# A change to a kernel

A Trainium2 kernel in Tile for eight cores. Each change is traced through the code before it is run; then its result is given, and at the end why.

## The inputs

From the reference program:

~~~python
kernel_name = 'mk_metaformer_d1_conv_nchw256_r4_f57372'
_drawn_inputs = setup_float32
def setup_float32(seed: int=0):
    np.random.seed(seed)
    _w = jnp.asarray
    def _rec_inputs():
        import jax
        import jax.numpy as jnp
        _gk = jax.random.key(0)
        x = -7.109e-05 + 0.9999 * jax.random.normal(jax.random.fold_in(_gk, 1), (16, 64, 32, 32), jnp.float32)
        return x
    x = _rec_inputs()
    def _L0_conv_setup():
        import jax, jax.numpy as jnp
        import numpy as np
        B, C, H, W_ = (16, 64, 32, 32)
        key = jax.random.key(0)
        k1, k2 = jax.random.split(key)
        x = jax.random.normal(k1, (B, C, H, W_), dtype=jnp.float32)
        Wm = jax.random.normal(k2, (C, C), dtype=jnp.float32) * (1.0 / np.sqrt(C))
        b = jnp.zeros((C,), dtype=jnp.float32)
        return {'x': x, 'W': Wm, 'b': b}
    _L0_conv_all = _L0_conv_setup()
    _L0_conv_in = {k: v for k, v in _L0_conv_all.items() if k in ('W', 'b')}
    del _L0_conv_all
    def _L0_ffn_setup():
        import math
        import jax, jax.numpy as jnp
        import numpy as np
        CAPACITY_FACTOR = 1.25
        key = jax.random.key(0)
        ks = jax.random.split(key, 5)
        B, L, D, F, E = (8, 2048, 64, 256, 8)
        h = jax.random.normal(ks[0], (B, L, D), dtype=jnp.float32)
        gate_w = jax.random.normal(ks[1], (D, E), dtype=jnp.float32) * 0.02
        gate_b = jnp.zeros((E,), dtype=jnp.float32)
        w1 = jax.random.normal(ks[2], (E, D, F), dtype=jnp.float32) * (1.0 / math.sqrt(D))
        b1 = jnp.zeros((E, F), dtype=jnp.float32)
        w2 = jax.random.normal(ks[3], (E, F, D), dtype=jnp.float32) * (1.0 / math.sqrt(F))
        b2 = jnp.zeros((E, D), dtype=jnp.float32)
        return {'h': h, 'gate_w': gate_w, 'gate_b': gate_b, 'w1': w1, 'b1': b1, 'w2': w2, 'b2': b2}
    _L0_ffn_all = _L0_ffn_setup()
    _L0_ffn_in = {k: v for k, v in _L0_ffn_all.items() if k in ('gate_w', 'gate_b', 'w1', 'b1', 'w2', 'b2')}
    del _L0_ffn_all
    return {'x': x, 'L0_conv_W': _L0_conv_in['W'], 'L0_conv_b': _L0_conv_in['b'], 'L0_ffn_gate_w': _L0_ffn_in['gate_w'], 'L0_ffn_gate_b': _L0_ffn_in['gate_b'], 'L0_ffn_w1': _L0_ffn_in['w1'], 'L0_ffn_b1': _L0_ffn_in['b1'], 'L0_ffn_w2': _L0_ffn_in['w2'], 'L0_ffn_b2': _L0_ffn_in['b2']}
def setup_float32(seed=0):
    import zlib
    import numpy as np
    out = dict(_drawn_inputs(seed))
    spreads = {'L0_conv_b': (0.0, 0.529),
     'L0_ffn_gate_b': (0.0, 0.1),
     'L0_ffn_b1': (0.0, 0.8),
     'L0_ffn_b2': (0.0, 0.8)}
    factors = {}
    for name, (base, spread) in spreads.items():
        noise = np.random.default_rng([zlib.crc32(name.encode()), seed]).standard_normal(out[name].shape)
        drawn = base * np.exp(spread * noise) if base else spread * noise
        out[name] = jnp.asarray(drawn.astype(out[name].dtype))
    for name, factor in factors.items():
        out[name] = (out[name] * factor).astype(out[name].dtype)
    return out
def setup_inputs():
    return {k: jnp.asarray(v).astype(jnp.bfloat16) for k, v in setup_float32(0).items()}
~~~

## The kernel

This version passes the check below.

~~~python
import numpy as np
import ml_dtypes
from concourse import mybir, bass
from concourse.libnrt import (
    PhysicalAddress,
    get_dma_mask_from_physical,
    logical_to_physical_core_id,
)
CAP = 2560.0
def input_shard_spec():
    return {"x": (("core_a", "core_b", "hbm"), None, None, None)}
def _consts():
    I64 = np.eye(64)
    J64 = np.ones((64, 64))
    C = I64 - J64 / 64.0
    Z = np.zeros((64, 64))
    cm = np.block([[C, Z], [Z, C]])
    dup0 = np.block([[C, C], [Z, Z]])
    dup1 = np.block([[Z, Z], [C, C]])
    blk = np.block([[J64, Z], [Z, J64]]) / 64.0
    ident = np.eye(128)
    p = np.arange(128)
    tri = (p[:, None] < p[None, :]).astype(np.float64)
    e = p % 8
    s = (p // 8 % 2) * 8 + p // 16
    trs = ((s[:, None] < s[None, :]) & (e[:, None] == e[None, :])).astype(np.float64)
    etot = (e[:, None] == np.arange(8)[None, :]).astype(np.float64)
    blk2 = np.zeros((128, 2))
    blk2[:64, 0] = 1 / 64.0
    blk2[64:, 1] = 1 / 64.0
    bm16 = np.zeros((128, 16))
    bm16[:64, :8] = 1
    bm16[64:, 8:] = 1
    sums = np.block([[Z, I64, Z], [Z, I64, Z]])
    sel = np.zeros((128, 2, 4, 128))
    for b in range(2):
        for j in range(4):
            for l in range(2):
                sel[b * 8 + 2 * j + l, b, j, l * 64:(l + 1) * 64] = 1.0
    sel = sel.reshape(128, 1024)
    ramp = np.tile(np.arange(8, 0, -1)[None, :], (128, 1))
    ones = np.ones((128, 1))
    dI = np.concatenate([I64, I64], axis=0)
    a = np.concatenate([cm, dI, blk2, bm16, blk, ident, ramp, ones], axis=1)
    b = np.concatenate([dup0, dup1, tri, trs, etot, sums, sel], axis=1)
    bf = ml_dtypes.bfloat16
    return a.astype(bf), b.astype(bf)
def kernel(tc, ins, outs):
    nc = tc.nc
    bf = mybir.dt.bfloat16
    f32 = mybir.dt.float32
    ALU = mybir.AluOpType
    ACT = mybir.ActivationFunctionType
    AX = mybir.AxisListType
    V, S, G, T = nc.vector, nc.scalar, nc.gpsimd, nc.tensor
    ca_np, cb_np = _consts()
    ca_d = nc.inline_tensor(ca_np, name="ca")
    cb_d = nc.inline_tensor(cb_np, name="cb")
    lt = np.zeros((8, 64), np.float32)
    for r in range(8):
        lt[r, : 8 * r] = 1.0
    lt_d = nc.inline_tensor(lt, name="lt")
    with (
        tc.sbuf_pool(name="sbuf", bufs=1) as sb,
        tc.psum_pool(name="ps", bufs=1) as pp,
        tc.tile_pool(name="dr", bufs=1, space=bass.MemoryType.DRAM) as dr,
    ):
        def tl(name, shape, dt=bf):
            return sb.tile(shape, dt, name=name)
        cnt = [0]
        def bank(b, shape, dt=f32):
            cnt[0] += 1
            return pp.tile(shape, dt, name=f"b{b}_{cnt[0]}", offset=b * 2048)
        ENG = mybir.EngineType
        with tc.manual_schedule(engines={ENG.PE, ENG.Activation, ENG.DVE, ENG.Pool}):
            _body(tc, ins, outs, tl, bank, dr, ca_d, cb_d, lt_d, ca_np.shape[1], cb_np.shape[1])
def _body(tc, ins, outs, tl, bank, dr, ca_d, cb_d, lt_d, NA, NB):
    nc = tc.nc
    bf = mybir.dt.bfloat16
    f32 = mybir.dt.float32
    ALU = mybir.AluOpType
    ACT = mybir.ActivationFunctionType
    AX = mybir.AxisListType
    V, S, G, T = nc.vector, nc.scalar, nc.gpsimd, nc.tensor
    HS = (0, 1)
    def mm(out, lhsT, rhs, start=True, stop=True):
        T.matmul(out, lhsT, rhs, start=start, stop=stop)
    def tt(out, in0, in1, op):
        V.tensor_tensor(out=out, in0=in0, in1=in1, op=op)
    xsrc = ins["x"][:, :, :, :].rearrange("b c h w -> (b c) (h w)")
    x = [tl(f"x{h}", [128, 512]) for h in HS]
    NC = 210
    ca = tl("ca_sb", [128, NA - NC])
    cmt = tl("cmt", [128, NC])
    cb = tl("cb_sb", [128, NB])
    wg = tl("wg", [64, 73])
    gbb = tl("gbb", [128, 8])
    b1p = tl("b1p", [128, 512])
    b2p = tl("b2p", [128, 128])
    oti = [tl(f"oti{h}", [128, 512]) for h in HS]
    w1 = tl("w1", [128, 4, 256])
    w2 = tl("w2", [128, 2, 8, 64])
    ltm = tl("ltm", [1, 64], f32)
    land = [tl(f"land{q}", [128, 8, 256]) for q in range(5)]
    W, gw = ins["L0_conv_W"], ins["L0_ffn_gate_w"]
    cbv = ins["L0_conv_b"][:].rearrange("(c o) -> c o", o=1)
    b1, b2 = ins["L0_ffn_b1"], ins["L0_ffn_b2"]
    nc.sync.dma_start(out=cmt[:], in_=ca_d[:, 0:NC])
    nc.scalar.dma_start(out=x[0][:], in_=xsrc[:, 0:512])
    S.preload_act_table_set("natural_log_exp_and_others")
    nc.gpsimd.dma_start(out=wg[:, 64:65], in_=cbv)
    nc.sync.dma_start(out=wg[:, 0:64], in_=W[:, :])
    nc.gpsimd.dma_start(out=wg[:, 65:73], in_=gw[:, :])
    nc.sync.dma_start(out=x[1][:], in_=xsrc[:, 512:1024])
    nc.gpsimd.dma_start(out=gbb[:], in_=ins["L0_ffn_gate_b"][:].rearrange("(o e) -> o e", o=1).broadcast_to([128, 8]))
    nc.sync.dma_start(out=ca[:], in_=ca_d[:, NC:NA])
    nc.sync.dma_start(out=cb[:], in_=cb_d[:, :])
    G.memset(oti[0][:], 0.0)
    G.memset(b1p[:], 0.0)
    G.memset(b2p[:], 0.0)
    G.memset(oti[1][:], 0.0)
    nc.sync.dma_start(out=w1[:], in_=ins["L0_ffn_w1"][:, :, :].rearrange("(j l) c f -> (l c) j f", l=2))
    for b in range(2):
        nc.sync.dma_start(out=b1p[16 + 8 * b:24 + 8 * b, 256 * b:256 * b + 256], in_=b1[:, :])
    for k in range(2):
        nc.sync.dma_start(out=w2[:, k], in_=ins["L0_ffn_w2"][:, k * 128:(k + 1) * 128, :].rearrange("e f d -> f e d"))
    for b in range(2):
        nc.sync.dma_start(out=b2p[16 + 8 * b:24 + 8 * b, 64 * b:64 * b + 64], in_=b2[:, :])
    pid = nc.sync.partition_id()
    nc.sync.dma_start(out=ltm[:], in_=lt_d[bass.ds(pid, 1), :])
    otd = [dr.tile([2, 16, 256], bf, name=f"otd{h}") for h in HS]
    def cutter(t):
        o = [0]
        def cut(n):
            a = t[:, o[0]:o[0] + n]
            o[0] += n
            return a
        return cut
    cut = cutter(cmt)
    cm, dI, blk2, bm16 = [cut(n) for n in (128, 64, 2, 16)]
    cut = cutter(ca)
    blk, ident, ramp, ones1 = [cut(n) for n in (128, 128, 8, 1)]
    cut = cutter(cb)
    dup0, dup1, tri, trs, etot, sums, sel = [cut(n) for n in (128, 128, 128, 128, 8, 192, 1024)]
    dup = cb[:, 0:256]
    e6 = tl("e6", [128, 1], f32)
    V.memset(e6[:], 1e-6)
    e5 = tl("e5", [128, 1], f32)
    V.memset(e5[:], 1e-5)
    onesf = tl("onesf", [1, 128], f32)
    V.memset(onesf[:], 1.0)
    cmf = tl("cmf", [128, 128], f32)
    PH = [slice(64 * b, 64 * b + 64) for b in range(2)]
    XC = [bank(h, [128, 512]) for h in HS]
    sq = [tl(f"sq{h}", [128, 512]) for h in HS]
    xb = [tl(f"xb{h}", [128, 512]) for h in HS]
    xr = bank(5, [128, 64])
    dW = bank(6, [128, 64])
    nbp = bank(4, [128, 1])
    gwp = bank(7, [128, 8])
    for b in range(2):
        mm(xr[PH[b]], x[0][PH[b], 0:1].broadcast_to([64, 64]), cm[PH[b], PH[b]])
    for b in range(2):
        mm(dW[PH[b]], dI[0:64], wg[:, 0:64])
    mm(XC[0][:], cm, x[0][:])
    for b in range(2):
        mm(nbp[PH[b]], dI[0:64], wg[:, 64:65])
    for b in range(2):
        mm(gwp[PH[b]], cm[0:64, 0:64], wg[:, 65:73])
    mm(XC[1][:], cm, x[1][:])
    Ws = tl("Ws", [128, 64], f32)
    V.tensor_copy(out=Ws[:], in_=dW[:])
    zj = tl("zj", [128, 2, 64], f32)
    gs = tl("gs", [128, 5], f32)
    vz, zn, rs0, eg, g = [gs[:, k:k + 1] for k in range(5)]
    S.activation(zj[:, 0], xr[:], ACT.Square, scale=0.125, accum_out=vz)
    V.scalar_tensor_tensor(out=zj[:, 1], in0=xr[:], scalar=-1.0, in1=Ws[:], op0=ALU.mult, op1=ALU.mult, accum_out=zn)
    lz = tl("lz", [128, 1], f32)
    nb = tl("nb", [128, 1], f32)
    eg1 = tl("eg1", [128, 1], f32)
    V.tensor_scalar(out=nb[:], in0=nbp[:], scalar1=-1.0, scalar2=None, op0=ALU.mult)
    S.activation(lz[:], vz, ACT.Ln, bias=e6[:])
    S.activation(rs0, lz[:], ACT.Exp, scale=-0.5)
    S.activation(sq[0][:], XC[0][:], ACT.Square)
    S.activation(eg, zn, ACT.Exp, scale=rs0, bias=nb[:])
    S.activation(sq[1][:], XC[1][:], ACT.Square)
    gwc = tl("gwc", [128, 18], f32)
    gwh = tl("gwh", [128, 2, 16])
    gbf = tl("gbf", [128, 8], f32)
    V.tensor_copy(out=gwc[:, 16:18], in_=blk2)
    b2e = lambda a: a.rearrange("p (b e) -> p b e", b=2)
    tt(b2e(gwc[:, 0:16]), gwp[:].unsqueeze(1).broadcast_to([128, 2, 8]), b2e(bm16), ALU.mult)
    V.tensor_copy(out=cmf[:], in_=cm)
    V.tensor_scalar(out=eg1[:], in0=eg, scalar1=1.0, scalar2=None, op0=ALU.add)
    V.reciprocal(out=g, in_=eg1[:])
    GQ = tl("GQ", [128, 18], f32)
    V.tensor_scalar(out=GQ[:], in0=gwc[:], scalar1=g, scalar2=None, op0=ALU.mult)
    V.tensor_copy(out=gwh[:, 0], in_=gwc[:, 0:16])
    tt(gwh[:, 1], gwc[:, 0:16], gwh[:, 0], ALU.subtract)
    rsq = tl("rsq", [128, 4])
    V.tensor_scalar(out=rsq[:, 0:2], in0=GQ[:, 16:18], scalar1=2.0, scalar2=None, op0=ALU.mult)
    V.tensor_scalar(out=rsq[:, 2:4], in0=GQ[:, 16:18], scalar1=g, scalar2=None, op0=ALU.mult)
    xtile = lambda t: x[t // 4][:, (t % 4) * 128:(t % 4 + 1) * 128]
    stile = lambda t: sq[t // 4][:, (t % 4) * 128:(t % 4 + 1) * 128]
    qp = bank(5, [128, 18])
    mm(qp[:], cmf[:], GQ[:])
    TE = bank(4, [128, 8, 18])
    for t in range(8):
        mm(TE[:, t, 0:16], xtile(t), gwh[:, 0], True, False)
        mm(TE[:, t, 0:16], xtile(t), gwh[:, 1], False, True)
        mm(TE[:, t, 16:18], stile(t), blk2)
    gqh = tl("gqh", [128, 2, 18])
    V.tensor_copy(out=gqh[:, 0], in_=qp[:])
    tt(gqh[:, 1], qp[:], gqh[:, 0], ALU.subtract)
    TL = bank(6, [128, 8, 22])
    for t in range(8):
        mm(TL[:, t, 0:18], xtile(t), gqh[:, 0], True, False)
        mm(TL[:, t, 0:18], xtile(t), gqh[:, 1], False, True)
        mm(TL[:, t, 18:22], stile(t), rsq[:])
    VB = [bank(2 + h, [128, 512]) for h in HS]
    for h in HS:
        mm(VB[h][:], blk, sq[h][:])
    sm = lambda n: tl(n, [128, 8, 2], f32)
    lv, cc1, ss1, lv2, r2, sq2 = [sm(n) for n in ("lv", "cc1", "ss1", "lv2", "r2", "sq2")]
    RR = tl("RR", [128, 8, 3, 2], f32)
    W6 = tl("W6", [128, 8, 3, 2], f32)
    hm2 = lambda n, dt=f32: [tl(f"{n}{h}", [128, 4, 2], dt) for h in HS]
    mx, pr, gm = hm2("mx"), hm2("pr"), hm2("gm", bf)
    s8 = lambda n, dt=f32: [tl(f"{n}{h}", [128, 4, 2, 8], dt) for h in HS]
    L, E_ = s8("L"), s8("E")
    Gm = s8("Gm", bf)
    OO = [tl(f"OO{h}", [128, 4, 32]) for h in HS]
    OH = tl("OH", [128, 8, 16])
    bc = lambda a: a.unsqueeze(3).broadcast_to([128, 4, 2, 8])
    f16 = lambda a: a.rearrange("p t b e -> p (t b) e")
    f2 = lambda a: a.rearrange("p t k b -> p t (k b)")
    ts = lambda h: slice(4 * h, 4 * h + 4)
    lnv = [tl(f"lnv{h}", [128, 512], f32) for h in HS]
    Rb = [tl(f"Rb{h}", [128, 512]) for h in HS]
    t1 = [tl(f"t1{h}", [128, 512]) for h in HS]
    S.activation(lv[:], TE[:, :, 16:18], ACT.Ln, bias=e6[:])
    S.activation(RR[:, :, 0:2], lv[:].unsqueeze(2).broadcast_to([128, 8, 2, 2]), ACT.Exp, scale=-0.5)
    S.activation(RR[:, :, 2], lv[:], ACT.Exp, scale=-1.0)
    for h in HS:
        V.tensor_copy(out=xb[h][:], in_=XC[h][:])
    S.activation(lnv[0][:], VB[0][:], ACT.Ln, bias=e6[:])
    S.activation(Rb[0][:], lnv[0][:], ACT.Exp, scale=-0.5)
    gdup = tl("gdup", [128, 256])
    V.tensor_scalar(out=gdup[:], in0=dup, scalar1=g, scalar2=None, op0=ALU.mult)
    V.tensor_copy(out=gbf[:], in_=gbb[:])
    tt(f2(W6[:]), TL[:, :, 16:22], f2(RR[:]), ALU.mult)
    for h in HS:
        tt(L[h][:], TL[:, ts(h), 0:16].rearrange("p t (b e) -> p t b e", b=2), bc(RR[:, ts(h), 0]), ALU.mult)
        if h == 0:
            tt(cc1[:], W6[:, :, 0], W6[:, :, 0], ALU.mult)
            tt(ss1[:], W6[:, :, 1], W6[:, :, 2], ALU.add)
    tt(cc1[:], TE[:, :, 16:18], cc1[:], ALU.subtract)
    tt(L[0][:], TE[:, ts(0), 0:16].rearrange("p t (b e) -> p t b e", b=2), L[0][:], ALU.add)
    tt(ss1[:], ss1[:], cc1[:], ALU.add)
    tt(L[1][:], TE[:, ts(1), 0:16].rearrange("p t (b e) -> p t b e", b=2), L[1][:], ALU.add)
    S.activation(lv2[:], ss1[:], ACT.Ln, bias=e5[:])
    S.activation(r2[:], lv2[:], ACT.Exp, scale=-0.5)
    S.activation(sq2[:], lv2[:], ACT.Exp, scale=0.5)
    ov = lambda h, k: OO[h][:, :, 16 * k:16 * k + 16].rearrange("p t (b e) -> p t b e", b=2)
    def route(h):
        tt(L[h][:], L[h][:], bc(r2[:, ts(h)]), ALU.mult)
        tt(f16(L[h][:]), f16(L[h][:]), gbf[:].unsqueeze(1).broadcast_to([128, 8, 8]), ALU.add)
        V.tensor_reduce(out=mx[h][:], in_=L[h][:], axis=AX.X, op=ALU.max)
        yield
        tt(L[h][:], L[h][:], bc(mx[h][:]), ALU.subtract)
        V.scalar_tensor_tensor(out=f16(Gm[h][:]), in0=f16(L[h][:]), scalar=0.0, in1=ramp.unsqueeze(1).broadcast_to([128, 8, 8]), op0=ALU.is_ge, op1=ALU.mult)
        V.tensor_reduce(out=gm[h][:], in_=Gm[h][:], axis=AX.X, op=ALU.max)
        tt(ov(h, 0), Gm[h][:], bc(gm[h][:]), ALU.is_equal)
        tt(ov(h, 1), ov(h, 0), bc(sq2[:, ts(h)]), ALU.mult)
        V.tensor_copy(out=OH[:, ts(h)], in_=OO[h][:, :, 0:16])
        S.activation(E_[h][:], L[h][:], ACT.Exp)
        yield
    S.activation(lnv[1][:], VB[1][:], ACT.Ln, bias=e6[:])
    S.activation(Rb[1][:], lnv[1][:], ACT.Exp, scale=-0.5)
    G.tensor_tensor(out=t1[1][:], in0=xb[1][:], in1=Rb[1][:], op=ALU.mult)
    tt(t1[0][:], xb[0][:], Rb[0][:], ALU.mult)
    route0, route1 = route(0), route(1)
    hdt = [tl(f"hd{h}", [128, 2, 2, 256]) for h in HS]
    hd = [hdt[q // 2][:, q % 2].rearrange("p b t -> p (b t)") for q in range(4)]
    qs = lambda q: slice((q % 2) * 256, (q % 2) * 256 + 256)
    HB = (2, 3, 1, 7)
    wb = bank(5, [128, 512])
    def warm(n):
        for _ in range(n):
            mm(wb[:], ident, x[0][:])
    def mkhd(h):
        hp = [bank(HB[2 * h + b], [128, 512]) for b in range(2)]
        for b in range(2):
            mm(hp[b][:], dup[:, b * 128:(b + 1) * 128], x[h][:], True, False)
        for b in range(2):
            mm(hp[b][:], gdup[:, b * 128:(b + 1) * 128], t1[h][:], False, True)
        for b in range(2):
            S.activation(hdt[h][:, :, b], hp[b][:].rearrange("p (q t) -> p q t", q=2), ACT.Copy)
    next(route0)
    mkhd(0)
    mkhd(1)
    next(route0)
    M = [tl(f"M{q}", [128, 4, 512]) for q in range(4)]
    xm = [tl(f"xm{i}", [128, 4, 512]) for i in range(2)]
    pot = bank(6, [32, 2, 512], bf)
    def mkot(h):
        for t in range(4):
            T.transpose(pot[:, h, t * 128:(t + 1) * 128], OO[h][:, t], ident)
        V.tensor_copy(out=oti[h][0:32, :], in_=pot[:, h])
        for b in range(2):
            for q in range(2):
                if h or q:
                    nc.sync.dma_start(
                        out=otd[h][q].rearrange("(l j b) t -> b j l t", l=2, b=2)[b],
                        in_=oti[h][8 * b:8 * b + 8, q * 256:(q + 1) * 256])
        for q in (2 * h, 2 * h + 1):
            if q:
                for l in range(2):
                    nc.sync.dma_start(
                        out=M[q][64 * l:64 * l + 64].rearrange("c j t -> c (j t)"),
                        in_=otd[h][q % 2, 8 * l:8 * l + 8].rearrange("r t -> (r t)").unsqueeze(0).broadcast_to([64, 2048]))
    next(route1)
    mkot(0)
    next(route1)
    OHf = OH[:].rearrange("p t k -> p (t k)")
    csb = tl("csb", [128, 1])
    csp = bank(0, [128, 1])
    csB = csb[:].broadcast_to([128, 128])
    warm(1)
    pm = [bank(2 + j, [128, 2, 256]) for j in range(4)]
    for j in range(4):
        for b in range(2):
            mm(pm[j][:, b], sel[:, (b * 4 + j) * 128:(b * 4 + j + 1) * 128], oti[0][:, 0:256])
    mm(csp[:], OHf, ones1)
    fl = lambda a: a[:].rearrange("p a b -> p (a b)")
    tt(xm[0][:, 0], fl(pm[0]), hd[0], ALU.mult)
    tp = bank(0, [128, 8])
    for j in (1, 2, 3, 0):
        S.activation(M[0][:, j], fl(pm[j]), ACT.Copy)
        if j:
            tt(xm[0][:, j], M[0][:, j], hd[0], ALU.mult)
        if j == 1:
            V.tensor_copy(out=csb[:], in_=csp[:])
            mm(tp[:], csB, etot)
    pay = tl("pay", [1, 8], f32)
    V.tensor_copy(out=pay[:], in_=tp[0:1, :])
    mkot(1)
    for h in HS:
        V.tensor_reduce(out=pr[h][:], in_=E_[h][:], axis=AX.X, op=ALU.add)
    for h in HS:
        V.reciprocal(out=pr[h][:], in_=pr[h][:])
    for h in HS:
        tt(pr[h][:], pr[h][:], r2[:, ts(h)], ALU.mult)
    hm = [[tl(f"hm{i}{f}", [128, 512]) for f in range(2)] for i in range(2)]
    ym = [[tl(f"ym{i}{b}", [128, 4, 256]) for b in range(2)] for i in range(2)]
    ys = [[tl(f"ys{i}{b}", [128, 2, 256]) for b in range(2)] for i in range(2)]
    yb = [tl(f"yb{b}", [128, 4, 256]) for b in range(2)]
    tmp = [tl(f"tmp{i}", [128, 256], f32) for i in range(2)]
    outq = [tl(f"outq{q}", [128, 256]) for q in range(5)]
    pkc = [tl(f"pkc{h}", [128, 512]) for h in HS]
    x1 = [tl(f"x1{h}", [128, 512], f32) for h in HS]
    def ffn_x(q):
        tt(xm[q % 2][:], M[q][:], hd[q].unsqueeze(1).broadcast_to([128, 4, 512]), ALU.mult)
    def ffn_a(q):
        i = q % 2
        for f in range(2):
            z = bank(f, [128, 512])
            for j in range(4):
                mm(z[:], w1[:, j, f * 128:(f + 1) * 128], xm[i][:, j], j == 0, False)
            for b in range(2):
                mm(z[:, b * 256:(b + 1) * 256], b1p[:, b * 256 + f * 128:b * 256 + (f + 1) * 128], oti[q // 2][:, qs(q)], False, b == 1)
            S.activation(hm[i][f][:], z[:], ACT.Relu)
    def ffn_b(q, b, direct=False):
        i = q % 2
        y = bank(2 + 2 * b, [128, 4, 256])
        bs = slice(b * 256, (b + 1) * 256)
        for j0 in range(2):
            for k, j in ((0, j0), (0, j0 + 2), (1, j0), (1, j0 + 2)):
                mm(y[:, j], w2[:, k, 2 * j:2 * j + 2, :].rearrange("p e d -> p (e d)"), hm[i][k][:, bs], k == 0, k == 1)
        if direct:
            tt(ym[i][b][:], y[:], M[q][:, :, bs], ALU.mult)
        else:
            S.activation(yb[b][:], y[:], ACT.Copy)
            tt(ym[i][b][:], yb[b][:], M[q][:, :, bs], ALU.mult)
        if q < 3:
            tt(ys[i][b][:], ym[i][b][:, 0:2], ym[i][b][:, 2:4], ALU.add)
            tt(ys[i][b][:, 0], ys[i][b][:, 0], ys[i][b][:, 1], ALU.add)
    def ffn_c(q):
        i = q % 2
        py = bank(7, [128, 256])
        mm(py[:], b2p[:], oti[q // 2][:, qs(q)], True, False)
        for b in range(2):
            mm(py[:], sums[:, 64 - 64 * b:192 - 64 * b], ys[i][b][:, 0], False, b == 1)
        tt(tmp[i][:], py[:], pkc[q // 2][:, qs(q)], ALU.mult)
        tt(outq[q][:], tmp[i][:], x1[q // 2][:, qs(q)], ALU.add)
    def ffn_last(b):
        q, i = 3, 1
        py = bank(7 - b, [128, 256])
        ps = slice(64 * b, 64 * b + 64)
        mm(py[:], b2p[:], oti[1][:, qs(q)], True, False)
        for j in range(4):
            mm(py[:], sums[:, 64 - 64 * b:192 - 64 * b], ym[i][b][:, j], False, j == 3)
        tt(tmp[i][ps], py[ps], pkc[1][ps, qs(q)], ALU.mult)
        tt(outq[q + b][ps], tmp[i][ps], x1[1][ps, qs(q)], ALU.add)
    ffn_a(0)
    every = tl("every", [1, 8, 8], f32)
    with tc.collective(replica_groups=[list(range(8))], shared_outs=[every[:], *[l[:] for l in land]], sems=7) as cc:
        cc.remote_dma_broadcast_einops(every[:], pay[:], remote_sem=cc.sems[0], repeat="R p f -> S p R f")
        cc.wait_inc(cc.sems[0], 16, acquire=[every[:]])
        for h in HS:
            xg = tl(f"xg{h}", [128, 512])
            V.tensor_scalar(out=xg[:], in0=t1[h][:], scalar1=g, scalar2=None, op0=ALU.mult)
            G.tensor_tensor(out=x1[h][:], in0=xg[:], in1=x[h][:], op=ALU.add)
        masked = tl("masked", [1, 8, 8], f32)
        tt(masked[:], every[:], ltm[:].rearrange("p (r e) -> p r e", r=8), ALU.mult)
        base = tl("base", [1, 8], f32)
        V.tensor_reduce(out=base[:], in_=masked[:].rearrange("p r e -> p e r"), axis=AX.X, op=ALU.add)
        rkp = bank(4, [128, 16, 8])
        rkf = rkp[:].rearrange("p s e -> p (s e)")
        mm(rkf, tri, OHf, True, False)
        mm(rkf, csB, trs, False, False)
        mm(rkp[:], onesf[:], base[:].unsqueeze(1).broadcast_to([1, 16, 8]), False, True)
        rk = tl("rk", [128, 16, 8], f32)
        pos = tl("pos", [128, 16], f32)
        tt(rk[:], rkp[:], OHf.rearrange("p (s e) -> p s e", e=8), ALU.mult)
        V.tensor_reduce(out=pos[:], in_=rk[:], axis=AX.X, op=ALU.add)
        pkx = tl("pkx", [128, 8, 2, 64])
        for h in HS:
            pk = tl(f"pk{h}", [128, 4, 2])
            V.scalar_tensor_tensor(out=pk[:], in0=pos[:].rearrange("p (t b) -> p t b", b=2)[:, ts(h)], scalar=CAP, in1=pr[h][:], op0=ALU.is_lt, op1=ALU.mult)
            G.tensor_copy(out=pkx[:, ts(h)], in_=pk[:].unsqueeze(3).broadcast_to([128, 4, 2, 64]))
        ffn_x(1)
        ffn_b(0, 0)
        ffn_b(0, 1)
        def mkpk(h):
            pkp = bank(6, [128, 512])
            for t in range(4):
                mm(pkp[:, t * 128:(t + 1) * 128], pkx[:, 4 * h + t].rearrange("p b d -> p (b d)"), ident)
            S.activation(pkc[h][:], pkp[:], ACT.Copy)
        od = outs[0][:, :, :, :].rearrange("(r b) c h w -> (b c) r (h w)", b=2)
        def ship(*parts):
            ets = [mybir.EngineType.Pool, mybir.EngineType.SP] + [mybir.EngineType.Activation] * (len(parts) > 1)
            for arm in tc.SwitchCoreId(ets, n=128):
                rank = arm.logical % 8
                phys = lambda rr: logical_to_physical_core_id(arm.logical - rank + rr, arm.node_id_4, trn_type="TRN2")
                root = phys(0)
                mask = lambda rr: get_dma_mask_from_physical(phys(rr), root)
                if rank:
                    pa = PhysicalAddress.from_phys(root, node_id=arm.node_id_4)
                    n = bin(mask(rank)).count("1")
                    for k, o in enumerate(parts):
                        ps = PS[o]
                        cc.remote_dma(land[o][ps, rank], outq[o][ps], remote_sem=cc.sems[1 + o], pid=pa.pnc, routing_id=pa.rid, dma_engine_mask=mask(rank), local_sem=cc.sems[6])
                    cc.wait_inc(cc.sems[6], n * len(parts), acquire_for_writing=[outq[o][PS[o]] for o in parts], block_collective=True)
                else:
                    tot = sum(bin(mask(rr)).count("1") for rr in range(1, 8))
                    cc.wait_entry_barrier(synchronizes=[land[o][:] for o in parts])
                    engs = (nc.sync, nc.scalar)
                    for k, o in enumerate(parts):
                        ps, cs = PS[o], CS[o]
                        engs[k].dma_start(out=od[ps, 0, cs], in_=outq[o][ps])
                    for k, o in enumerate(parts):
                        ps, cs = PS[o], CS[o]
                        cc.wait_inc(cc.sems[1 + o], tot, acquire=[land[o][ps]])
                        engs[k].dma_start(out=od[ps, 1:8, cs], in_=land[o][ps, 1:8])
        PS = [slice(0, 128)] * 3 + [slice(0, 64), slice(64, 128)]
        CS = [slice(256 * o, 256 * o + 256) for o in (0, 1, 2, 3, 3)]
        ffn_a(1)
        mkpk(0)
        ffn_x(2)
        ffn_c(0)
        ship(0)
        ffn_b(1, 0)
        ffn_b(1, 1)
        ffn_x(3)
        ffn_a(2)
        mkpk(1)
        ffn_c(1)
        ship(1)
        ffn_b(2, 0)
        ffn_b(2, 1)
        ffn_a(3)
        ffn_c(2)
        ship(2)
        ffn_b(3, 0)
        ffn_b(3, 1, True)
        ffn_last(0)
        ffn_last(1)
        ship(3, 4)
~~~

## The check

Each version is built for the chip and then run in the instruction-level simulator with its race detector on. The run must end, and the outputs must be finite and agree with the reference within bounds. A version can fail by a data race, a semaphore race, a deadlock, NaN or inf, wrong values, a read of memory that it has not written, or a refusal by the build. The simulator fills memory that was never written with NaN and refuses most reads of bytes that still belong to an earlier tile. Tile gives a tile its slot at its first write; tiles of one tag take their slots in the order in which the code first writes them, while other ready work may be reordered; a deadlock over slots is found when the kernel is built. The race detector takes semaphore waits and drains, with what follows from them, as order. Queue order serves between TensorE's matmuls and transposes, except in the row-tile case below; on another engine it does not order a compute instruction's write after an earlier compute instruction's read, whatever the distance. It also counts as data races, when nothing orders them, two engines on one PSUM bank and 32-partition quadrant, reads included; two matmuls from different row tiles of one tiling mode into one bank and quadrant; and two Pool instructions in which different Q7 cores both read or both write the same 16 partitions, the cores being counted from each operand's start partition. A wait on an engine's compute instruction covers its earlier compute instructions. Most reads of SBUF or PSUM bytes last written under another tensor's name are refused, padding included.

## Change 1, to the kernel above

~~~diff
--- before.py
+++ after.py
@@ -32,19 +32,19 @@
     bm16[:64, :8] = 1
     bm16[64:, 8:] = 1
     sums = np.block([[Z, I64, Z], [Z, I64, Z]])
-    sel = np.zeros((128, 2, 4, 128))
+    sel = np.zeros((16, 2, 4, 128))
     for b in range(2):
         for j in range(4):
             for l in range(2):
                 sel[b * 8 + 2 * j + l, b, j, l * 64:(l + 1) * 64] = 1.0
-    sel = sel.reshape(128, 1024)
+    sel = sel.reshape(16, 1024)
     ramp = np.tile(np.arange(8, 0, -1)[None, :], (128, 1))
     ones = np.ones((128, 1))
     dI = np.concatenate([I64, I64], axis=0)
-    a = np.concatenate([cm, dI, blk2, bm16, blk, ident, ramp, ones], axis=1)
-    b = np.concatenate([dup0, dup1, tri, trs, etot, sums, sel], axis=1)
+    a = np.concatenate([cm, dI, blk2, bm16, blk, ident, ramp, ones, dup0, dup1], axis=1)
+    b = np.concatenate([tri, trs, etot, sums], axis=1)
     bf = ml_dtypes.bfloat16
-    return a.astype(bf), b.astype(bf)
+    return a.astype(bf), b.astype(bf), sel.astype(bf)
 def kernel(tc, ins, outs):
     nc = tc.nc
     bf = mybir.dt.bfloat16
@@ -53,9 +53,10 @@
     ACT = mybir.ActivationFunctionType
     AX = mybir.AxisListType
     V, S, G, T = nc.vector, nc.scalar, nc.gpsimd, nc.tensor
-    ca_np, cb_np = _consts()
+    ca_np, cb_np, sel_np = _consts()
     ca_d = nc.inline_tensor(ca_np, name="ca")
     cb_d = nc.inline_tensor(cb_np, name="cb")
+    sel_d = nc.inline_tensor(sel_np, name="sel")
     lt = np.zeros((8, 64), np.float32)
     for r in range(8):
         lt[r, : 8 * r] = 1.0
@@ -73,8 +74,8 @@
             return pp.tile(shape, dt, name=f"b{b}_{cnt[0]}", offset=b * 2048)
         ENG = mybir.EngineType
         with tc.manual_schedule(engines={ENG.PE, ENG.Activation, ENG.DVE, ENG.Pool}):
-            _body(tc, ins, outs, tl, bank, dr, ca_d, cb_d, lt_d, ca_np.shape[1], cb_np.shape[1])
-def _body(tc, ins, outs, tl, bank, dr, ca_d, cb_d, lt_d, NA, NB):
+            _body(tc, ins, outs, tl, bank, pp, dr, ca_d, cb_d, sel_d, lt_d, ca_np.shape[1], cb_np.shape[1])
+def _body(tc, ins, outs, tl, bank, pp, dr, ca_d, cb_d, sel_d, lt_d, NA, NB):
     nc = tc.nc
     bf = mybir.dt.bfloat16
     f32 = mybir.dt.float32
@@ -95,7 +96,8 @@
     cb = tl("cb_sb", [128, NB])
     wg = tl("wg", [64, 73])
     gbb = tl("gbb", [128, 8])
-    b1p = tl("b1p", [128, 512])
+    b1r = tl("b1r", [8, 256])
+    sel = tl("sel_sb", [16, 1024])
     b2p = tl("b2p", [128, 128])
     oti = [tl(f"oti{h}", [128, 512]) for h in HS]
     w1 = tl("w1", [128, 4, 256])
@@ -114,18 +116,17 @@
     nc.sync.dma_start(out=x[1][:], in_=xsrc[:, 512:1024])
     nc.gpsimd.dma_start(out=gbb[:], in_=ins["L0_ffn_gate_b"][:].rearrange("(o e) -> o e", o=1).broadcast_to([128, 8]))
     nc.sync.dma_start(out=ca[:], in_=ca_d[:, NC:NA])
-    nc.sync.dma_start(out=cb[:], in_=cb_d[:, :])
     G.memset(oti[0][:], 0.0)
-    G.memset(b1p[:], 0.0)
     G.memset(b2p[:], 0.0)
     G.memset(oti[1][:], 0.0)
     nc.sync.dma_start(out=w1[:], in_=ins["L0_ffn_w1"][:, :, :].rearrange("(j l) c f -> (l c) j f", l=2))
-    for b in range(2):
-        nc.sync.dma_start(out=b1p[16 + 8 * b:24 + 8 * b, 256 * b:256 * b + 256], in_=b1[:, :])
+    nc.sync.dma_start(out=b1r[:], in_=b1[:, :])
+    nc.sync.dma_start(out=sel[:], in_=sel_d[:, :])
+    nc.sync.dma_start(out=cb[:], in_=cb_d[:, :])
     for k in range(2):
         nc.sync.dma_start(out=w2[:, k], in_=ins["L0_ffn_w2"][:, k * 128:(k + 1) * 128, :].rearrange("e f d -> f e d"))
     for b in range(2):
-        nc.sync.dma_start(out=b2p[16 + 8 * b:24 + 8 * b, 64 * b:64 * b + 64], in_=b2[:, :])
+        nc.sync.dma_start(out=b2p[32 + 8 * b:40 + 8 * b, 64 * b:64 * b + 64], in_=b2[:, :])
     pid = nc.sync.partition_id()
     nc.sync.dma_start(out=ltm[:], in_=lt_d[bass.ds(pid, 1), :])
     otd = [dr.tile([2, 16, 256], bf, name=f"otd{h}") for h in HS]
@@ -139,10 +140,9 @@
     cut = cutter(cmt)
     cm, dI, blk2, bm16 = [cut(n) for n in (128, 64, 2, 16)]
     cut = cutter(ca)
-    blk, ident, ramp, ones1 = [cut(n) for n in (128, 128, 8, 1)]
+    blk, ident, ramp, ones1, dup = [cut(n) for n in (128, 128, 8, 1, 256)]
     cut = cutter(cb)
-    dup0, dup1, tri, trs, etot, sums, sel = [cut(n) for n in (128, 128, 128, 128, 8, 192, 1024)]
-    dup = cb[:, 0:256]
+    tri, trs, etot, sums = [cut(n) for n in (128, 128, 8, 192)]
     e6 = tl("e6", [128, 1], f32)
     V.memset(e6[:], 1e-6)
     e5 = tl("e5", [128, 1], f32)
@@ -153,7 +153,6 @@
     PH = [slice(64 * b, 64 * b + 64) for b in range(2)]
     XC = [bank(h, [128, 512]) for h in HS]
     sq = [tl(f"sq{h}", [128, 512]) for h in HS]
-    xb = [tl(f"xb{h}", [128, 512]) for h in HS]
     xr = bank(5, [128, 64])
     dW = bank(6, [128, 64])
     nbp = bank(4, [128, 1])
@@ -162,28 +161,25 @@
         mm(xr[PH[b]], x[0][PH[b], 0:1].broadcast_to([64, 64]), cm[PH[b], PH[b]])
     for b in range(2):
         mm(dW[PH[b]], dI[0:64], wg[:, 0:64])
-    mm(XC[0][:], cm, x[0][:])
     for b in range(2):
         mm(nbp[PH[b]], dI[0:64], wg[:, 64:65])
     for b in range(2):
         mm(gwp[PH[b]], cm[0:64, 0:64], wg[:, 65:73])
-    mm(XC[1][:], cm, x[1][:])
+    for h in HS:
+        mm(XC[h][:], cm, x[h][:])
     Ws = tl("Ws", [128, 64], f32)
     V.tensor_copy(out=Ws[:], in_=dW[:])
     zj = tl("zj", [128, 2, 64], f32)
-    gs = tl("gs", [128, 5], f32)
-    vz, zn, rs0, eg, g = [gs[:, k:k + 1] for k in range(5)]
+    gs = tl("gs", [128, 8], f32)
+    vz, zn, rs0, eg, g, lz, nb, eg1 = [gs[:, k:k + 1] for k in range(8)]
     S.activation(zj[:, 0], xr[:], ACT.Square, scale=0.125, accum_out=vz)
+    S.activation(lz, vz, ACT.Ln, bias=e6[:])
+    S.activation(rs0, lz, ACT.Exp, scale=-0.5)
+    V.tensor_scalar(out=nb, in0=nbp[:], scalar1=-1.0, scalar2=None, op0=ALU.mult)
     V.scalar_tensor_tensor(out=zj[:, 1], in0=xr[:], scalar=-1.0, in1=Ws[:], op0=ALU.mult, op1=ALU.mult, accum_out=zn)
-    lz = tl("lz", [128, 1], f32)
-    nb = tl("nb", [128, 1], f32)
-    eg1 = tl("eg1", [128, 1], f32)
-    V.tensor_scalar(out=nb[:], in0=nbp[:], scalar1=-1.0, scalar2=None, op0=ALU.mult)
-    S.activation(lz[:], vz, ACT.Ln, bias=e6[:])
-    S.activation(rs0, lz[:], ACT.Exp, scale=-0.5)
-    S.activation(sq[0][:], XC[0][:], ACT.Square)
-    S.activation(eg, zn, ACT.Exp, scale=rs0, bias=nb[:])
-    S.activation(sq[1][:], XC[1][:], ACT.Square)
+    S.activation(eg, zn, ACT.Exp, scale=rs0, bias=nb)
+    for h in HS:
+        S.activation(sq[h][:], XC[h][:], ACT.Square)
     gwc = tl("gwc", [128, 18], f32)
     gwh = tl("gwh", [128, 2, 16])
     gbf = tl("gbf", [128, 8], f32)
@@ -191,37 +187,46 @@
     b2e = lambda a: a.rearrange("p (b e) -> p b e", b=2)
     tt(b2e(gwc[:, 0:16]), gwp[:].unsqueeze(1).broadcast_to([128, 2, 8]), b2e(bm16), ALU.mult)
     V.tensor_copy(out=cmf[:], in_=cm)
-    V.tensor_scalar(out=eg1[:], in0=eg, scalar1=1.0, scalar2=None, op0=ALU.add)
-    V.reciprocal(out=g, in_=eg1[:])
+    V.tensor_copy(out=gwh[:, 0], in_=gwc[:, 0:16])
+    tt(gwh[:, 1], gwc[:, 0:16], gwh[:, 0], ALU.subtract)
+    V.tensor_scalar(out=eg1, in0=eg, scalar1=1.0, scalar2=None, op0=ALU.add)
+    V.reciprocal(out=g, in_=eg1)
     GQ = tl("GQ", [128, 18], f32)
     V.tensor_scalar(out=GQ[:], in0=gwc[:], scalar1=g, scalar2=None, op0=ALU.mult)
-    V.tensor_copy(out=gwh[:, 0], in_=gwc[:, 0:16])
-    tt(gwh[:, 1], gwc[:, 0:16], gwh[:, 0], ALU.subtract)
     rsq = tl("rsq", [128, 4])
     V.tensor_scalar(out=rsq[:, 0:2], in0=GQ[:, 16:18], scalar1=2.0, scalar2=None, op0=ALU.mult)
     V.tensor_scalar(out=rsq[:, 2:4], in0=GQ[:, 16:18], scalar1=g, scalar2=None, op0=ALU.mult)
+    G.tensor_scalar(out=b1r[:], in0=b1r[:], scalar1=1 / 64.0, scalar2=None, op0=ALU.mult)
+    gdup = tl("gdup", [128, 256])
+    V.tensor_scalar(out=gdup[:], in0=dup, scalar1=g, scalar2=None, op0=ALU.mult)
+    V.tensor_copy(out=gbf[:], in_=gbb[:])
     xtile = lambda t: x[t // 4][:, (t % 4) * 128:(t % 4 + 1) * 128]
     stile = lambda t: sq[t // 4][:, (t % 4) * 128:(t % 4 + 1) * 128]
-    qp = bank(5, [128, 18])
-    mm(qp[:], cmf[:], GQ[:])
     TE = bank(4, [128, 8, 18])
     for t in range(8):
         mm(TE[:, t, 0:16], xtile(t), gwh[:, 0], True, False)
         mm(TE[:, t, 0:16], xtile(t), gwh[:, 1], False, True)
+    for t in range(4):
         mm(TE[:, t, 16:18], stile(t), blk2)
+    qp = bank(5, [128, 18])
+    mm(qp[:], cmf[:], GQ[:])
+    for t in range(4, 8):
+        mm(TE[:, t, 16:18], stile(t), blk2)
+    VB = [bank(2 + h, [128, 512]) for h in HS]
+    mm(VB[0][:], blk, sq[0][:])
     gqh = tl("gqh", [128, 2, 18])
     V.tensor_copy(out=gqh[:, 0], in_=qp[:])
     tt(gqh[:, 1], qp[:], gqh[:, 0], ALU.subtract)
     TL = bank(6, [128, 8, 22])
     for t in range(8):
+        mm(TL[:, t, 18:22], stile(t), rsq[:])
+    for t in range(8):
         mm(TL[:, t, 0:18], xtile(t), gqh[:, 0], True, False)
         mm(TL[:, t, 0:18], xtile(t), gqh[:, 1], False, True)
-        mm(TL[:, t, 18:22], stile(t), rsq[:])
-    VB = [bank(2 + h, [128, 512]) for h in HS]
-    for h in HS:
-        mm(VB[h][:], blk, sq[h][:])
-    sm = lambda n: tl(n, [128, 8, 2], f32)
-    lv, cc1, ss1, lv2, r2, sq2 = [sm(n) for n in ("lv", "cc1", "ss1", "lv2", "r2", "sq2")]
+    mm(VB[1][:], blk, sq[1][:])
+    sm = lambda n, dt=f32: tl(n, [128, 8, 2], dt)
+    lv, cc1, ss1, lv2, r2 = [sm(n) for n in ("lv", "cc1", "ss1", "lv2", "r2")]
+    sq2 = sm("sq2", bf)
     RR = tl("RR", [128, 8, 3, 2], f32)
     W6 = tl("W6", [128, 8, 3, 2], f32)
     hm2 = lambda n, dt=f32: [tl(f"{n}{h}", [128, 4, 2], dt) for h in HS]
@@ -241,13 +246,8 @@
     S.activation(lv[:], TE[:, :, 16:18], ACT.Ln, bias=e6[:])
     S.activation(RR[:, :, 0:2], lv[:].unsqueeze(2).broadcast_to([128, 8, 2, 2]), ACT.Exp, scale=-0.5)
     S.activation(RR[:, :, 2], lv[:], ACT.Exp, scale=-1.0)
-    for h in HS:
-        V.tensor_copy(out=xb[h][:], in_=XC[h][:])
     S.activation(lnv[0][:], VB[0][:], ACT.Ln, bias=e6[:])
     S.activation(Rb[0][:], lnv[0][:], ACT.Exp, scale=-0.5)
-    gdup = tl("gdup", [128, 256])
-    V.tensor_scalar(out=gdup[:], in0=dup, scalar1=g, scalar2=None, op0=ALU.mult)
-    V.tensor_copy(out=gbf[:], in_=gbb[:])
     tt(f2(W6[:]), TL[:, :, 16:22], f2(RR[:]), ALU.mult)
     for h in HS:
         tt(L[h][:], TL[:, ts(h), 0:16].rearrange("p t (b e) -> p t b e", b=2), bc(RR[:, ts(h), 0]), ALU.mult)
@@ -261,52 +261,63 @@
     S.activation(lv2[:], ss1[:], ACT.Ln, bias=e5[:])
     S.activation(r2[:], lv2[:], ACT.Exp, scale=-0.5)
     S.activation(sq2[:], lv2[:], ACT.Exp, scale=0.5)
-    ov = lambda h, k: OO[h][:, :, 16 * k:16 * k + 16].rearrange("p t (b e) -> p t b e", b=2)
-    def route(h):
-        tt(L[h][:], L[h][:], bc(r2[:, ts(h)]), ALU.mult)
-        tt(f16(L[h][:]), f16(L[h][:]), gbf[:].unsqueeze(1).broadcast_to([128, 8, 8]), ALU.add)
-        V.tensor_reduce(out=mx[h][:], in_=L[h][:], axis=AX.X, op=ALU.max)
-        yield
-        tt(L[h][:], L[h][:], bc(mx[h][:]), ALU.subtract)
-        V.scalar_tensor_tensor(out=f16(Gm[h][:]), in0=f16(L[h][:]), scalar=0.0, in1=ramp.unsqueeze(1).broadcast_to([128, 8, 8]), op0=ALU.is_ge, op1=ALU.mult)
-        V.tensor_reduce(out=gm[h][:], in_=Gm[h][:], axis=AX.X, op=ALU.max)
-        tt(ov(h, 0), Gm[h][:], bc(gm[h][:]), ALU.is_equal)
-        tt(ov(h, 1), ov(h, 0), bc(sq2[:, ts(h)]), ALU.mult)
-        V.tensor_copy(out=OH[:, ts(h)], in_=OO[h][:, :, 0:16])
-        S.activation(E_[h][:], L[h][:], ACT.Exp)
-        yield
     S.activation(lnv[1][:], VB[1][:], ACT.Ln, bias=e6[:])
     S.activation(Rb[1][:], lnv[1][:], ACT.Exp, scale=-0.5)
-    G.tensor_tensor(out=t1[1][:], in0=xb[1][:], in1=Rb[1][:], op=ALU.mult)
-    tt(t1[0][:], xb[0][:], Rb[0][:], ALU.mult)
-    route0, route1 = route(0), route(1)
+    tt(t1[0][:], XC[0][:], Rb[0][:], ALU.mult)
+    wc = tl("wc", [128, 4, 256])
+    def mkw(k, bk):
+        wp = bank(bk, [128, 2, 256])
+        mm(wp[:].rearrange("p j f -> p (j f)"), cm, w1[:, 2 * k:2 * k + 2].rearrange("p j f -> p (j f)"), True, False)
+        for j in range(2):
+            mm(wp[:, j], sel[0:8, (2 * k + j) * 128:(2 * k + j + 1) * 128], b1r[:], False, j == 1)
+        S.activation(wc[:, 2 * k:2 * k + 2], wp[:], ACT.Copy)
     hdt = [tl(f"hd{h}", [128, 2, 2, 256]) for h in HS]
     hd = [hdt[q // 2][:, q % 2].rearrange("p b t -> p (b t)") for q in range(4)]
     qs = lambda q: slice((q % 2) * 256, (q % 2) * 256 + 256)
-    HB = (2, 3, 1, 7)
-    wb = bank(5, [128, 512])
-    def warm(n):
-        for _ in range(n):
-            mm(wb[:], ident, x[0][:])
-    def mkhd(h):
-        hp = [bank(HB[2 * h + b], [128, 512]) for b in range(2)]
+    HB = (7, 2, 0, 3)
+    hp = [bank(HB[k], [128, 512]) for k in range(4)]
+    def hdx(h):
         for b in range(2):
-            mm(hp[b][:], dup[:, b * 128:(b + 1) * 128], x[h][:], True, False)
+            mm(hp[2 * h + b][:], dup[:, b * 128:(b + 1) * 128], x[h][:], True, False)
+    def hdg(h):
         for b in range(2):
-            mm(hp[b][:], gdup[:, b * 128:(b + 1) * 128], t1[h][:], False, True)
+            for t in range(4):
+                mm(hp[2 * h + b][:, t * 128:(t + 1) * 128], sq2[:, 4 * h + t, b:b + 1].broadcast_to([128, 128]), ident, False, False)
+            mm(hp[2 * h + b][:], gdup[:, b * 128:(b + 1) * 128], t1[h][:], False, True)
+    def hde(h):
         for b in range(2):
-            S.activation(hdt[h][:, :, b], hp[b][:].rearrange("p (q t) -> p q t", q=2), ACT.Copy)
-    next(route0)
-    mkhd(0)
-    mkhd(1)
-    next(route0)
+            S.activation(hdt[h][:, :, b], hp[2 * h + b][:].rearrange("p (q t) -> p q t", q=2), ACT.Copy)
+    mkw(0, 5)
+    hdx(0)
+    hdg(0)
+    hde(0)
+    hdx(1)
+    mkw(1, 5)
+    ov = lambda h, k: OO[h][:, :, 16 * k:16 * k + 16].rearrange("p t (b e) -> p t b e", b=2)
+    for h in HS:
+        tt(L[h][:], L[h][:], bc(r2[:, ts(h)]), ALU.mult)
+    for h in HS:
+        tt(f16(L[h][:]), f16(L[h][:]), gbf[:].unsqueeze(1).broadcast_to([128, 8, 8]), ALU.add)
+    for h in HS:
+        V.tensor_reduce(out=mx[h][:], in_=L[h][:], axis=AX.X, op=ALU.max)
+    for h in HS:
+        tt(L[h][:], L[h][:], bc(mx[h][:]), ALU.subtract)
+    for h in HS:
+        V.scalar_tensor_tensor(out=f16(Gm[h][:]), in0=f16(L[h][:]), scalar=0.0, in1=ramp.unsqueeze(1).broadcast_to([128, 8, 8]), op0=ALU.is_ge, op1=ALU.mult)
+    for h in HS:
+        V.tensor_reduce(out=gm[h][:], in_=Gm[h][:], axis=AX.X, op=ALU.max)
+    for h in HS:
+        tt(ov(h, 0), Gm[h][:], bc(gm[h][:]), ALU.is_equal)
     M = [tl(f"M{q}", [128, 4, 512]) for q in range(4)]
     xm = [tl(f"xm{i}", [128, 4, 512]) for i in range(2)]
-    pot = bank(6, [32, 2, 512], bf)
+    pb = bank(6, [128, 1024], bf)
+    pot = pb[:, 0:512]
+    pc = pb[:, 512:544].bitcast(f32)
+    csp, tp = pc[:, 0:1], pc[:, 8:16]
+    def tr(h, k):
+        for t in range(4):
+            T.transpose(pot[32 * k:32 * k + 16, t * 128:(t + 1) * 128], OO[h][:, t, 16 * k:16 * k + 16], ident)
     def mkot(h):
-        for t in range(4):
-            T.transpose(pot[:, h, t * 128:(t + 1) * 128], OO[h][:, t], ident)
-        V.tensor_copy(out=oti[h][0:32, :], in_=pot[:, h])
         for b in range(2):
             for q in range(2):
                 if h or q:
@@ -319,38 +330,54 @@
                     nc.sync.dma_start(
                         out=M[q][64 * l:64 * l + 64].rearrange("c j t -> c (j t)"),
                         in_=otd[h][q % 2, 8 * l:8 * l + 8].rearrange("r t -> (r t)").unsqueeze(0).broadcast_to([64, 2048]))
-    next(route1)
+    tr(0, 0)
+    tt(t1[1][:], XC[1][:], Rb[1][:], ALU.mult)
+    for h in HS:
+        V.tensor_copy(out=OH[:, ts(h)], in_=OO[h][:, :, 0:16])
+    V.tensor_copy(out=oti[0][0:16, 0:256], in_=pot[0:16, 0:256])
+    V.tensor_copy(out=oti[0][0:16, 256:512], in_=pot[0:16, 256:512])
     mkot(0)
-    next(route1)
     OHf = OH[:].rearrange("p t k -> p (t k)")
     csb = tl("csb", [128, 1])
-    csp = bank(0, [128, 1])
     csB = csb[:].broadcast_to([128, 128])
-    warm(1)
-    pm = [bank(2 + j, [128, 2, 256]) for j in range(4)]
+    mm(csp, OHf, ones1)
+    PMB = (5, 1, 4, 2)
+    pm = [bank(PMB[j], [128, 2, 256]) for j in range(4)]
     for j in range(4):
         for b in range(2):
-            mm(pm[j][:, b], sel[:, (b * 4 + j) * 128:(b * 4 + j + 1) * 128], oti[0][:, 0:256])
-    mm(csp[:], OHf, ones1)
+            mm(pm[j][:, b], sel[:, (b * 4 + j) * 128:(b * 4 + j + 1) * 128], oti[0][0:16, 0:256])
     fl = lambda a: a[:].rearrange("p a b -> p (a b)")
+    V.tensor_copy(out=csb[:], in_=csp)
+    mm(tp, csB, etot)
     tt(xm[0][:, 0], fl(pm[0]), hd[0], ALU.mult)
-    tp = bank(0, [128, 8])
+    pay = tl("pay", [1, 8], f32)
     for j in (1, 2, 3, 0):
         S.activation(M[0][:, j], fl(pm[j]), ACT.Copy)
         if j:
             tt(xm[0][:, j], M[0][:, j], hd[0], ALU.mult)
         if j == 1:
-            V.tensor_copy(out=csb[:], in_=csp[:])
-            mm(tp[:], csB, etot)
-    pay = tl("pay", [1, 8], f32)
-    V.tensor_copy(out=pay[:], in_=tp[0:1, :])
+            V.tensor_copy(out=pay[:], in_=tp[0:1, :])
+            for h in HS:
+                tt(ov(h, 1), ov(h, 0), bc(sq2[:, ts(h)]), ALU.mult)
+    for k in range(2):
+        if k == 0:
+            tr(0, 1)
+            S.activation(oti[0][32:48, :], pot[32:48, :], ACT.Copy)
+    for k in range(2):
+        tr(1, k)
+    V.tensor_copy(out=oti[1][0:16, :], in_=pot[0:16, :])
+    S.activation(oti[1][32:48, :], pot[32:48, :], ACT.Copy)
     mkot(1)
     for h in HS:
+        S.activation(E_[h][:], L[h][:], ACT.Exp)
+    for h in HS:
         V.tensor_reduce(out=pr[h][:], in_=E_[h][:], axis=AX.X, op=ALU.add)
     for h in HS:
         V.reciprocal(out=pr[h][:], in_=pr[h][:])
     for h in HS:
         tt(pr[h][:], pr[h][:], r2[:, ts(h)], ALU.mult)
+    hdg(1)
+    hde(1)
     hm = [[tl(f"hm{i}{f}", [128, 512]) for f in range(2)] for i in range(2)]
     ym = [[tl(f"ym{i}{b}", [128, 4, 256]) for b in range(2)] for i in range(2)]
     ys = [[tl(f"ys{i}{b}", [128, 2, 256]) for b in range(2)] for i in range(2)]
@@ -364,11 +391,9 @@
     def ffn_a(q):
         i = q % 2
         for f in range(2):
-            z = bank(f, [128, 512])
+            z = bank((f if q else 7 - 6 * f), [128, 512])
             for j in range(4):
-                mm(z[:], w1[:, j, f * 128:(f + 1) * 128], xm[i][:, j], j == 0, False)
-            for b in range(2):
-                mm(z[:, b * 256:(b + 1) * 256], b1p[:, b * 256 + f * 128:b * 256 + (f + 1) * 128], oti[q // 2][:, qs(q)], False, b == 1)
+                mm(z[:], wc[:, j, f * 128:(f + 1) * 128], xm[i][:, j], j == 0, j == 3)
             S.activation(hm[i][f][:], z[:], ACT.Relu)
     def ffn_b(q, b, direct=False):
         i = q % 2
~~~

### Trace

1. The diff, hunk by hunk.
 - `_consts`: `sel` shrinks to 16 rows and becomes its own tensor; `dup0, dup1` move from `b` to `a`.
 - Loads: `b1p` becomes `b1r` [8,256], `sel` [16,1024] is added, `b2p` rows become 32..47, and the `cb` load comes later.
 - Head: `XC` matmuls grouped, `xb` removed, `lz, nb, eg1` become columns of `gs`, `gdup`/`gbf` come earlier, and a Pool scale of `b1r` is added.
 - `TE`, `qp`, `TL`, `VB` matmuls reordered; `sq2` becomes bf16.
 - `t1` reads `XC` directly; new `mkw` (bank 5) makes `wc`; `hdx/hdg/hde` use banks 7,2,0,3; `warm` goes.
 - Routing is unrolled over both halves; one tile `pb` in bank 6 holds `pot`, `csp` and `tp`.
 - `oti` rows 0:16 and 32:48; `pm` in banks 5,1,4,2; `E_` and `hdg(1)` come later.
 - `ffn_a`: `wc` replaces `w1`, no bias matmul, z in banks 7 and 1 for q=0.

2. Constants. `a` has 128+64+2+16 = 210 columns first, matching `NC = 210`, then 128+128+8+1+128+128. The `ca` cutter takes (128,128,8,1,256), so `dup` is both blocks. `b` is 128+128+8+192, exactly the `cb` cutter. All of `ca`, `cb` and `sel` is written by a DMA under its own name before any read.

3. Is the bias algebra still right? Before, z was `w1` on M·hd plus b1·sq2, with hd = C(x + g·t1). Now `mkw` gives wc = C·w1 + b1/64 in each channel row. For k=1, j=1 the selector is `sel[0:8, 3*128:4*128]`, where rows 6 and 7 carry ones in columns 0:64 and 64:128: experts 6 and 7, as `(j l)` packs them. `hdg` adds sq2 to every channel: the stationary is a [128,128] broadcast and the moving operand `ident`, so out[m,n] = sq2[n] for tile 4h+t, batch b. Then wcᵀ(Ch + sq2·1) = w1ᵀCCh + w1ᵀC1·sq2 + (b1/64)(1ᵀCh + 64·sq2). C·1 is 0 and CC = C, so this is w1ᵀCh + b1·sq2. The values agree.

4. Is rounding a danger? Entries 63/64 and -1/64 are exact in bf16, and so is scaling b1 by 1/64. `wc` entries near 0.125 round by about 2e-4; over 64 channels with sq2 near 1 that is about 1e-3 on z. The bf16 `sq2` costs a relative 2^-9. These are the sizes already met with bf16 `hd` and `w1`.

5. b2. `b2p` rows 32..47 meet `oti` rows 32..47, written by `S.activation(oti[0][32:48, :], pot[32:48, :], ACT.Copy)` and its h=1 twin. These rows hold one-hot times sq2; `pkc` carries r2, so the product is b2 times the probability. Rows 16 to 31 and 48 to 127 of `oti`, and all other rows of `b2p`, come from whole-tile memsets; rows 0:16 of `oti` meet zeros in `b2p`.

6. Pool: `G.tensor_scalar(out=b1r[:], in0=b1r[:], ...)` is an SBUF operation from partition 0 to 7, in and out on one Q7 core. Its neighbours on Pool are the memsets of other tiles. The DMA writes `b1r` first, and the matmuls in `mkw` come later; Tile makes both waits.

7. Banks in order of use. Bank 0: `XC[0]`, last read by `tt(t1[0]...)`, then `hp[2]` from `hdx(1)`, then z (f=0) from q=1 on. Bank 1: `XC[1]`, last read by `tt(t1[1]...)`, then `pm[1]`, then z (f=1). Bank 2: `VB[0]`, `hp[1]` (drained in `hde(0)`), `pm[3]`, then the `ffn_b` tiles of b=0. Bank 3: `VB[1]`, read by `lnv[1]` before `hdx(1)`, then `hp[3]`, then the `ffn_b` tiles of b=0. Bank 4: `nbp`, `TE`, `pm[2]`, `rkp`, then the `ffn_b` tiles of b=1. Bank 5: `xr`, `qp`, two `wp`, `pm[0]`, then the `ffn_b` tiles of b=1. Bank 6: `dW`, `TL`, `pb`, `pkp`, then `py` of `ffn_last(1)`. Bank 7: `gwp`, `hp[0]`, z (f=0), `py`. Each last access stands ahead of the next tile's first write in code.

8. Is any tile touched again after its bank has a newer tenant? The candidates are `hp[2]` and `hp[3]`, open from `hdx(1)` until `hde(1)`. In between, PE writes banks 5 (`mkw(1,5)`), 6 (`tr`, `csp`, `tp`), and 5,1,4,2 (`pm`). None is 0 or 3. The first two-bank `ffn_b` tile, banks 2 and 3, is after `hde(1)`. No slot cycle arises.

9. Written bits. `hdx` starts each hp bank over its full 512 columns, setting every bit; the four sq2 matmuls and the `gdup` matmul all use start False, so they add. No foreign start hits banks 0 or 3 meanwhile. In `wp`, one start covers 512 columns and both selector matmuls add. In `TE`, each pair for t is start then add with nothing between them; `stile` groups are single matmuls. `TL` now does the `stile` singles first, and each xtile pair is still consecutive. `ffn_a` starts at j=0 and stops at j=3.

10. Bank 6 sharing. `pc = pb[:, 512:544].bitcast(f32)` is bytes 1024..1087, apart from `pot` at 0..1023. Could `mm(csp, ...)` run while DVE still reads `pot[0:16]`? `OH` is ready before those copies, so data alone does not hold PE back. Both are accesses of one PSUM tile in one bank by two engines, which Tile serializes within a tensor whatever the columns. Then `csb` precedes `mm(tp, csB, etot)` by data. `pay` reads quadrant 0 while `tr(0,1)` writes quadrant 1; the PSUM page of the Trainium skill says different quadrants of a bank do not collide. `tr(1,0)` and `tr(1,1)` overwrite bytes already read by the DVE and ScalarE copies, tracked as ordinary overlaps. A transpose clearing bits does not hurt `csp` or `tp`: neither accumulates afterwards, and clearing touches bits, not data.

11. Legality. `tr` writes [16,128] bf16 at partition 0 or 32, a legal column start; input [128,16] and `ident` are bf16, and 128 unit-step columns fill whole 4-byte words. Matmuls with K=8 and K=16 start at partition 0 on both operands (`sel[0:8]` with `b1r`; `sel` with `oti[0][0:16]`), the same row position 0 as the K=128 matmul in `wp`, so no pair of row tiles meets. `t1` takes one PSUM input. GpSimd has no PSUM operand. New DVE operations with two SBUF inputs start at partition 0.

12. Queue cycles. PE: `tr(0,0)`, `csp`, eight `pm`, `tp`, `tr(0,1)`, `tr(1,*)`, `hdg(1)`, `ffn_a(0)`. DVE: one-hots, `t1[1]`, `OH`, `oti` copies, `csb`, xm j=0, j=1, `pay`, the `ov(h,1)` pair, j=2, j=3. `tr(0,1)` waits for `ov(0,1)`, which stands on DVE behind xm j=1, which needs M j=1 from ScalarE, which needs `pm[1]`, already ahead on PE. `pm[1]` waits for `t1[1]`, ahead of the `oti` copies that feed it. ScalarE then copies M, `oti[0]`, `oti[1]`, `E_`, `hde(1)`, each fed by earlier PE or DVE work. No loop closes.

13. Reads before writes: `hd[2]`, `hd[3]` are first used in `ffn_x(2)`, after `hde(1)`. `OO` columns 16:32 are read only after `ov(h,1)`. `otd` DMAs read `oti` rows 0:16 after their copies; ScalarE's later writes are rows 32:48. `xg` needs `t1[1]`, written earlier on DVE. `wb`, `xb` and `b1p` have no reader left.

14. Weighing. No fault was found. The riskiest new access is `csp`/`tp` beside `pot` in bank 6, closed by their being slices of the single tile `pb = bank(6, [128, 1024], bf)`. The next is the long-open `hp[2]`/`hp[3]` groups, closed by `PMB = (5, 1, 4, 2)` staying off banks 0 and 3. Forecast: the version passes; the residual risk is the builder's treatment of the bitcast view or the new Pool instruction.

Verdict before the run: it passes the check (chance of passing: 86 in 100).

### Result

The version passed the check.

## Why change 1 passed

A near version read memory that it had not written, or went out of bounds:

~~~text
concourse.bass_interp.WorkerFailure: Worker process crashed during simulation: 1 (exit code 1), 2 (exit code 1), 3 (exit code 1), 4 (exit code 1), 5 (exit code 1), 6 (exit code 1), 7 (exit code 1), 8 (exit code 1)
Worker 1 raised RuntimeError: Attempt to read data for psum tensor b6_18_366 (id: 18) accessed memory that's potentially conflicting with
- b6_11_238 (line 74, id: 11)
(The other workers' errors are in this exception's `raised`, and on stderr.)
~~~

From that version to this one:

~~~diff
--- before.py
+++ after.py
@@ -363,8 +363,9 @@
         if k == 0:
             tr(0, 1)
-            V.tensor_copy(out=oti[0][32:48, :], in_=pot[32:48, :])
+            S.activation(oti[0][32:48, :], pot[32:48, :], ACT.Copy)
     for k in range(2):
         tr(1, k)
-    V.tensor_copy(out=oti[1][0:48, :], in_=pot[0:48, :])
+    V.tensor_copy(out=oti[1][0:16, :], in_=pot[0:16, :])
+    S.activation(oti[1][32:48, :], pot[32:48, :], ACT.Copy)
     mkot(1)
     for h in HS:
~~~

The place that could break is the read of `pot` in bank 6. `tr` writes only `pot[32 * k:32 * k + 16, ...]`: partitions 0 to 15 and 32 to 47. Partitions 16 to 31 of `pot`'s columns are never written under the new tile's name. This version copies the two written bands separately: `oti[1][0:16, :]` from `pot[0:16, :]`, and `oti[1][32:48, :]` from `pot[32:48, :]`. Rows 16 to 31 of `oti[1]` keep the memset's zeros.

The near version had `V.tensor_copy(out=oti[1][0:48, :], in_=pot[0:48, :])`, crossing the gap. Counting `bank` calls makes `b6_18` the tile `pb` (bank 6) and `b6_11` the tile `TL`, which wrote 8·22 fp32, 704 bytes, on all 128 partitions. The message names that pair, and among the differing lines only the 0:48 copy reads 16 to 31. Moving the copies to ScalarE plays no part in this message.

The deciding rule is the check's, stated with the task and shown by the message: most reads of bytes last written under another tensor's name are refused, this copy's among them. Before the change `T.transpose` filled all 32 rows that `oti[h][0:32, :]` read, so no gap existed.

On a chip. No chip run of this version is shown, and a pass in the simulator leaves that open.

The trace in hindsight. No step that the forecast rests on is false. Two details are off: step 13 puts the first use of `hd[3]` in `ffn_x(2)`, where the code has it later, in `ffn_x(3)`, and step 6 names only the Pool memsets ahead of the `b1r` scale, while the next Pool compute instruction in the code is the `G.tensor_tensor` that makes `x1`. The forecast is supported by steps 7 to 10 and 13 for bank tenancy, written bits and early readers. What they miss is the gap: step 11 gives the transposes as [16,128] "at partition 0 or 32", and step 5 names rows 32..47, but no step sets the copies' partitions against the transposes' to show that 16 to 31 go unread. Step 14 ranks the `csp`/`tp` sharing of bank 6 first and leaves the bitcast view and the Pool scale as builder doubts, a guess; the pass settles both for the build and simulator. The pass also bears out step 10's sharing in the simulator's detector.

To carry over. When a transposed block is split into bands at quadrant starts, compare the partition range of every PSUM read with the rows the transposes write: a copy spanning two bands also reads the unwritten rows between, still the bank's earlier tile's.
